# A change to a kernel

A Trainium2 kernel in raw Bass. Each change is traced through the code before it is run; then its result is given, and at the end why.

## The inputs

The reference program's inputs, by name, type and shape:

~~~text
L0_attn_x: float32 [16, 256, 128]
L0_attn_Wq: float32 [128, 128]
L0_attn_bq: float32 [128]
L0_attn_Wk: float32 [128, 128]
L0_attn_bk: float32 [128]
L0_attn_Wv: float32 [128, 128]
L0_attn_bv: float32 [128]
L0_attn_Wo: float32 [128, 128]
L0_attn_bo: float32 [128]
L0_ffn_norm1_w: float32 [128]
L0_ffn_norm2_w: float32 [128]
L0_ffn_wq: float32 [128, 128]
L0_ffn_wk: float32 [128, 128]
L0_ffn_wv: float32 [128, 128]
L0_ffn_wo: float32 [128, 128]
L0_ffn_router_w: float32 [128, 8]
L0_ffn_sh_gate: float32 [128, 256]
L0_ffn_sh_up: float32 [128, 256]
L0_ffn_sh_down: float32 [256, 128]
L0_ffn_e_gate: float32 [8, 128, 256]
L0_ffn_e_up: float32 [8, 128, 256]
L0_ffn_e_down: float32 [8, 256, 128]
L1_attn_W: float32 [400, 128]
L1_ffn_router_w: float32 [8, 128]
L1_ffn_router_b: float32 [8]
L1_ffn_experts_inter: float32 [7, 128, 512]
L1_ffn_experts_out: float32 [7, 512, 128]
~~~

## The kernel

This version passes the check below. Parts that the changes do not touch are left out, as marked.

~~~python
import functools
from collections import namedtuple
from contextlib import ExitStack
import concourse.bass as bass
from concourse import mybir
import numpy as np
F32 = mybir.dt.float32
F16 = mybir.dt.float16
BF16 = mybir.dt.bfloat16
I32 = mybir.dt.int32
U32 = mybir.dt.uint32
ALU = mybir.AluOpType
ACT = mybir.ActivationFunctionType
AX = mybir.AxisListType
ds = bass.ds
P = 128
NB, S, D = 16, 256, 128
NT = NB * S
NTILE = NT // P
# ... lines 20 to 22 left out
NE = 8
F0 = 256
F1 = 512
# ... lines 26 to 31 left out
C_IDENT = 0
# ... lines 33 to 35 left out
C_COL = C_AFTER + P
K_QUERY, K_KEY = 0, 1
# ... lines 38 to 68 left out
        self.eng, self.sem, self.per, self.b, self.k = eng, sem, per, b, 0
# ... lines 70 to 80 left out
class Choice:
# ... lines 82 to 93 left out
        self.two = sb("two", [P, NTILE], F32)
        self.gap = sb("gap", [P, NTILE], F32)
    def step(self, dve, lk, cst, part, k):
# ... lines 97 to 102 left out
        one, two, gap = self.one[:, part], self.two[:, part], self.gap[:, part]
# ... lines 104 to 148 left out
class Region:
    def __init__(self, nc, at, end):
        self.nc, self.at, self.end = nc, -(-at // 32) * 32, end
    def __call__(self, name, shape, dt):
        size = WIDTH[dt]
        for n in shape[1:]:
            size *= n
        tile = self.nc.alloc_sbuf_tensor_at(name, shape, dt, offset=self.at)
        self.at += -(-size // 32) * 32
        assert self.at <= self.end, (name, self.at, self.end)
        return tile
SOFT_STEPS = 2 * NB
SOFT_BYTES = 34 * 1024
WEIGHTED_BYTES = 12 * 6 * P * 4
# ... lines 163 to 171 left out
def soft_layers(nc, region, take, X, XB, cst, QK, Vx, weights, experts, split, arriving, loaded, w, cstb, dram):
# ... lines 173 to 175 left out
    with ExitStack() as ctx:
        def sb(name, shape, dt):
            return region(f"{name}S", shape, dt)
        def pb(name, shape, dt):
            return ctx.enter_context(nc.psum_tensor(f"{name}S", shape, dt))
        def sem(name):
            return take(f"{name}S")
# ... lines 183 to 190 left out
        half = sb("half", [P, 2, TC], F32)
# ... lines 192 to 198 left out
        PT = sb("PT", [P, NPT, TC * S], F32)
# ... lines 200 to 236 left out
        def bank(name):
# ... lines 238 to 286 left out
        def gpsimd(pool, guests):
            pool.memset(half[:], -0.5).then_inc(s_half, 1)
# ... lines 289 to 308 left out
            def residual(b):
                pool.wait_ge(s_pve, b + 1)
                pool.tensor_tensor(prs[:], pve[:], half[:, 0, :], ALU.pow).then_inc(s_prs, 1)
# ... lines 312 to 318 left out
                pool.tensor_tensor(xt, xt, tmp[:], ALU.add).then_inc(s_post, 1)
# ... lines 320 to 354 left out
        def turned_out(act, t):
            reach(act, full["YT"], t + 1)
            reach(act, full["PR"], t)
            act.activation(ynT[:], bank("YT")[:, 0:S], ACT.Copy).then_inc(free["YT"], 1)
# ... lines 359 to 363 left out
        def scalar(act, guests):
            def shifts(t, a):
# ... lines 366 to 368 left out
                act.activation(nm[:, a, :], bank(name)[0:8, 0:S], ACT.Copy, scale=-1.0).then_inc(free[name], 1)
            def turned_in(t):
                reach(act, full["T"], t + 1)
                reach(act, full["V"], t)
                act.activation(yT[:], bank("T")[:, 0:S], ACT.Copy).then_inc(free["T"], 1)
# ... lines 374 to 446 left out
        def take_out(dve, t):
# ... lines 448 to 454 left out
            else:
                dve.wait_ge(s_y, t + 1)
                xt = XB[:, b * TC:b * TC + TC, :]
                dve.tensor_tensor(xt, xt, ps, ALU.add).then_inc(free["PR"], 1)
# ... lines 459 to 464 left out
        def vector(dve, guests):
            def moments(t):
# ... lines 467 to 472 left out
                for c in range(TC):
                    dve.bn_stats(stats[:, c, :], rows_of(X, b)[c]).then_inc(s_ln, 1)
# ... lines 475 to 483 left out
            def low(t):
                dve.wait_ge(s_hi, t + 1)
                ps = bank("QK").rearrange("p (a s) -> p a s", a=2)
                if t < NB:
                    for k, name in enumerate(("bq", "bk")):
                        last = dve.scalar_tensor_tensor(HL[:, t % 3, 2 * k + 1, :], ps[:, k, :],
                                                        weights[0][name][:, 0:1], HL[:, t % 3, 2 * k, :],
                                                        ALU.add, ALU.subtract)
# ... lines 492 to 494 left out
            def post_moments(b):
# ... lines 496 to 502 left out
                dve.tensor_scalar(pve[:], pmv[:, :, 1], EPS_LN, None, ALU.add).then_inc(s_pve, 1)
            def largest(t, n):
# ... lines 505 to 508 left out
                at = 2 * (2 * (u % 2) + n % 2) + u // 2 % 2
                dve.tensor_reduce(mxs[:, u // 4, :, at], score_ps[:, n % 2, :].rearrange("p (c s) -> p c s", c=TC),
                                  AX.X, ALU.max).then_inc(s_max, 1)
# ... lines 512 to 530 left out
        ident = cst[:, C_IDENT:C_IDENT + P]
        def bank_free(pe, name, t):
            at = held_before(name, t)
            if at is not None:
                pe.wait_ge(free[at[0]], at[1] + 1)
        def turn_out(pe, t, a):
# ... lines 537 to 539 left out
            for c in range(TC):
                for k in range(2):
                    o = (c * 2 + k) * P
                    last = pe.transpose(bank(name)[:, o:o + P], OS[:, a, k, c * P:(c + 1) * P], ident)
            last.then_inc(full[name], 1)
        def out_turn(pe, t):
            bank_free(pe, "YT", t)
            pe.wait_ge(free["OTb"], t + 1)
            for c in range(TC):
                last = pe.transpose(bank("YT")[:, c * P:(c + 1) * P], yn[:, c, :], ident)
            last.then_inc(full["YT"], 1)
        def out_project(pe, t):
            bank_free(pe, "PR", t)
            pe.wait_ge(free["YT"], t + 1)
            for c in range(TC):
                last = pe.matmul(bank("PR")[:, c * D:(c + 1) * D], ynT[:, c * P:(c + 1) * P],
                                 weights[t // NB]["wo"][:], start=True, stop=True)
# ... lines 557 to 580 left out
        def tensor(pe, guests):
            def transposes(t):
# ... lines 583 to 586 left out
                for c in range(TC):
                    last = pe.transpose(bank("T")[:, c * P:(c + 1) * P], y[:, c, :], ident)
                last.then_inc(full["T"], 1)
            def project(t):
# ... lines 591 to 594 left out
                for k, name in enumerate(("wq", "wk")):
                    last = pe.matmul(bank("QK")[:, k * S:(k + 1) * S], weights[t // NB][name][:], yT[:],
                                     start=True, stop=True)
                last.then_inc(full["QK"], 1)
            def values(t):
                bank_free(pe, "V", t)
                for c in range(TC):
                    last = pe.matmul(bank("V")[:, c * D:(c + 1) * D], yT[:, c * P:(c + 1) * P],
                                     weights[t // NB]["wv"][:], start=True, stop=True)
                last.then_inc(full["V"], 1)
            def shift_rows(t, a):
# ... lines 606 to 608 left out
                for c in range(TC):
                    last = pe.transpose(bank(name)[0:8, c * P:(c + 1) * P], mxs[:, a, c, :], ident)
# ... lines 611 to 682 left out
def power_layer(nc, low, weighted_in, top, take, X, cst, cstb, QK, Vx, w, Y, chosen, router, bias, yd, wi, wo, gated, dram):
    NU, NE, NA, NW, WD, WU = H // 2, 4, 4, 12, 4 * P, 6 * P
# ... lines 685 to 687 left out
    with ExitStack() as ctx:
        def sb(name, shape, dt):
            region = weighted_in if name == "PT" else top if name in ("yn", "tmp", "YT") else low
            return region(f"{name}P", shape, dt)
        def pb(name, banks):
            return ctx.enter_context(nc.psum_tensor(f"{name}P", [P, banks, 512], F32))
        def sem(name):
            return take(f"{name}P")
# ... lines 696 to 700 left out
        half = sb("half", [P, TC], F32)
# ... lines 702 to 717 left out
        PT = sb("PT", [P, NW, WU], F32)
# ... lines 719 to 735 left out
        YT = sb("YT", [P, S], F32)
# ... lines 737 to 781 left out
        def bank(name, t=NB):
# ... lines 783 to 812 left out
        def batch_rows(t):
            return [X[:, t * TC + c, :] for c in range(TC)]
        def sync(sp):
# ... lines 816 to 830 left out
            rows = yd.rearrange("(t p) d -> p t d", p=P)
# ... lines 832 to 840 left out
            for t in STEPS:
# ... lines 842 to 845 left out
                if EXPERTS + 2 <= t < 2 * EXPERTS + 2:
                    e = t - EXPERTS - 2
                    sp.dma_start(wo[:, e, :, :], dram["L1_ffn_experts_out"][e].rearrange("(c f) d -> f c d", f=P))\
# ... lines 849 to 857 left out
        def fixed_rows(pool, k):
            if k == 0:
                pool.memset(half[:], -0.5).then_inc(s_zero, 1)
                pool.memset(eps[:, 0:1], EPS_POW).then_inc(s_zero, 1)
                pool.memset(eps[:, 1:2], EPS_LN).then_inc(s_zero, 1)
            elif k < 5:
                role, a = divmod(k - 1, 2)
                at = C_COL + (K_QUERY, K_KEY)[role]
                pool.tensor_copy(M[:, a, :, role, :], cst[:, at:at + 1].unsqueeze(2).to_broadcast([P, NG, S]))\
# ... lines 867 to 876 left out
        def guest_gpsimd(pool, what, t):
            if what == "fixed":
                fixed_rows(pool, t)
            elif what == "root":
# ... lines 881 to 883 left out
                pool.tensor_tensor(rs[:], ve[:], half[:], ALU.pow).then_inc(s_rs, 2)
            else:
                normalized(pool, t, int(what[-1]))
        def gpsimd(pool, guests):
# ... lines 888 to 893 left out
            def residual(t):
                pool.wait_ge(s_tmp, 2 * t + 2)
                xt = X[:, t * TC:t * TC + TC, :]
                pool.tensor_tensor(xt, xt, tmp[:], ALU.add).then_inc(s_post, 1)
# ... lines 898 to 913 left out
        def turned_in(act, t):
            reach(act, full["T"], t + 1)
            reach(act, full["V"], t)
            act.activation(yT[:], bank("T")[:, 0:S], ACT.Copy).then_inc(free["T"], 1)
        def high(act, t):
            reach(act, full["QK"], t + 1)
            act.activation(HL[:, t % 3, 0:3:2, :], bank("QK").rearrange("p (a s) -> p a s", a=2), ACT.Copy)\
               .then_inc(s_hi, 1)
        def first_part(act, t):
            reach(act, full["CS"], t + 1)
            reach(act, s_m, 96 * t)
            act.activation(parts[:, 0, :], bank("CS", t)[0:H, 0:S], ACT.Copy).then_inc(s_part, 1)
        def guest_scalar(act, what, t):
            wide = bank("V").rearrange("p (c s) -> p c s", c=TC)
# ... lines 928 to 944 left out
            elif what == "CS":
                act.wait_ge(full["CS"], t + 1)
                act.activation(fac[:, t, :, :], bank("CS", t)[:, S:S + 2 * H].rearrange("p (a h) -> p a h", a=2),
# ... lines 948 to 952 left out
        def scalar(act, guests):
            def values(t):
                reach(act, full["V"], t + 1)
                reach(act, free["V"], t)
                wide = bank("V").rearrange("p (c s) -> p c s", c=TC)
# ... lines 958 to 978 left out
            def factors(t):
                reach(act, full["CS"], t + 1)
                reach(act, s_yn, t - 2)
                act.activation(fac[:, t % 3, :, :], bank("CS")[:, S:S + 2 * H].rearrange("p (a h) -> p a h", a=2),
# ... lines 983 to 995 left out
            def route_turned(t):
                act.wait_ge(full["RT"], t + 1)
                reach(act, full["RL"], t)
                act.activation(YT[:], bank("RT")[:, 0:S], ACT.Copy).then_inc(free["RT"], 1)
# ... lines 1000 to 1058 left out
        def low_parts(dve, t):
            dve.wait_ge(s_hi, t + 1)
            dve.tensor_tensor(HL[:, t % 3, 1:4:2, :], bank("QK").rearrange("p (a s) -> p a s", a=2),
                              HL[:, t % 3, 0:3:2, :], ALU.subtract).then_inc(free["QK"], 1)
        def decay_rows(dve, t):
            dve.wait_ge(s_part, t + 1)
            reach(dve, s_m, 96 * t)
            dve.tensor_tensor(rest[:], bank("CS", t)[0:H, 0:S], parts[:, 0, :], ALU.subtract).then_inc(free["CS"], 1)
# ... lines 1067 to 1070 left out
        def guest_vector(dve, what, t):
            if what == "moments":
                moments(dve, t)
                dve.wait_ge(s_ln, 4 * t + 4)
                dve.tensor_scalar(ve[:], mv[:, :, 1], EPS_LN, None, ALU.add).then_inc(s_ve, 1)
# ... lines 1076 to 1084 left out
        def vector(dve, guests):
            def log_gates(t):
                dve.wait_ge(s_ge, 4 * t + 4)
                reach(dve, full["CS"], t)
                x = bank("V").rearrange("p (c s) -> p c s", c=TC)[:, :, D:D + H]
# ... lines 1090 to 1103 left out
            def turned(name):
                return bank(name).rearrange("p (h r) -> p h r", r=32)
# ... lines 1106 to 1120 left out
            def normalize_late(t):
                dve.wait_ge(full["OT1"], t + 1)
                dve.wait_ge(free["OT2"], t + 1)
                dve.tensor_tensor(far[:], turned("OT1")[:, :, 0:DH + 1], far[:], ALU.add).then_inc(free["OT1"], 1)
# ... lines 1125 to 1154 left out
            def take_logits(t):
                dve.wait_ge(full["RL"], t + 1)
                dve.tensor_tensor(chosen.logits[:, t * TC:t * TC + TC, :],
                                  bank("RL")[:, S:S + TC * 8].rearrange("p (c e) -> p c e", c=TC),
                                  bias[:].unsqueeze(1).to_broadcast([P, TC, 8]), ALU.add).then_inc(free["RL"], 1)
# ... lines 1160 to 1207 left out
        ident = cst[:, C_IDENT:C_IDENT + P]
        def transposes(pe, t):
            pe.wait_ge(s_y, 2 * t + 2)
            for c in range(TC):
                last = pe.transpose(bank("T")[:, c * P:(c + 1) * P], y[:, c, :], ident)
            last.then_inc(full["T"], 1)
        def project(pe, t):
            pe.wait_ge(free["T"], t + 1)
            for k, name in enumerate(("wq", "wk")):
                last = pe.matmul(bank("QK")[:, k * S:(k + 1) * S], w[name][:], yT[:], start=True, stop=True)
            last.then_inc(full["QK"], 1)
        def values_in(pe, t):
            for c in range(TC):
                last = pe.matmul(bank("V")[:, c * S:c * S + D + H], yT[:, c * P:(c + 1) * P], w["wv"][:],
                                 start=True, stop=True)
            last.then_inc(full["V"], 1)
        def cumulate(pe, t):
            pe.wait_ge(s_lg if t < EARLY_CS else free["V"], t + 1)
            pe.matmul(bank("CS", t)[0:H, 0:S], lg[:, 0, :], cst[:, C_TRI:C_TRI + S], start=True, stop=False)
            pe.matmul(bank("CS", t)[0:H, P:S], lg[:, 1, :], cst[:, C_TRI:C_TRI + P], start=False, stop=True)
            heads = [lg[:, c, :].rearrange("p (j a k) -> p a j k", j=NJ, a=2) for c in range(TC)]
            pe.matmul(bank("CS", t)[:, S:S + H], cst[:, C_AFTER:C_AFTER + P], heads[0], start=True, stop=True)
            pe.matmul(bank("CS", t)[:, S + H:S + 2 * H], cst[:, C_TRI:C_TRI + P], heads[1], start=True, stop=True)\
              .then_inc(full["CS"], 1)
        def bank_free(pe, name, t):
            at = held_before(name, t)
            if at is not None:
                pe.wait_ge(free[at[0]], at[1] + 1)
# ... lines 1236 to 1247 left out
        def tensor(pe, guests):
            def turn_out(t, a):
                name = f"OT{a}"
                pe.wait_ge(s_os, NG * t + NG)
                for g in range(NG):
                    last = pe.transpose(bank(name)[:, g * P:(g + 1) * P], OS[:, t % 2, a, g, :], ident)
                last.then_inc(full[name], 1)
            def route_turn(t):
                pe.wait_ge(s_Y, t + 1)
                for c in range(TC):
                    last = pe.transpose(bank("RT")[:, c * P:(c + 1) * P], Y[:, t * TC + c, :], ident)
                last.then_inc(full["RT"], 1)
            def route_score(t):
                pe.wait_ge(free["RT"], t + 1)
                for c in range(TC):
                    last = pe.matmul(bank("RL")[:, S + c * 8:S + c * 8 + 8], YT[:, c * P:(c + 1) * P], router[:],
# ... lines 1264 to 1378 left out
def load_weights(nc, region, take, cst, arriving, X, QK, Vx, w, weights, dram):
    with ExitStack() as ctx:
        def sem(name):
            return take(name)
        names = ["wq0", "wk0", "wv0", "wo0", "wq2", "wk2", "wv2"]
        rows = region("rows", [P, len(names), D], F32)
        gates = region("gates", [H + NE, D], F32)
        bias_v = region("bias_v", [P, 1], F32)
        bias_o = region("bias_o", [1, D], F32)
        bias_r = region("bias_r", [1, NE], F32)
        spread_v = region("spread_v", [P, P], F32)
        ones = region("ones", [NJ, NG, S], F16)
# ... lines 1391 to 1399 left out
        def sync(sp):
# ... lines 1401 to 1403 left out
            for k, (at, to) in enumerate(zip(arriving.CHUNKS, arriving.CHUNKS[1:])):
                sp.dma_start(X[:, at:to, :], xt[:, at:to, :]).then_inc(arriving.s_x[k], 16)
# ... lines 1406 to 1410 left out
            sp.dma_start(weights[1]["wo"][:], dram["L0_ffn_wo"]).then_inc(arriving.s_flat, 16)
# ... lines 1412 to 1437 left out
        def bias_tensor(pe):
            pe.wait_ge(s_spread, 1)
            pe.matmul(turned[:, 0, 0:D], spread_v[:], weights[0]["wo"][:], start=True, stop=False)
# ... lines 1441 to 1444 left out
        def vector(dve):
            for k, name in enumerate(("wq", "wk", "wv", "wo")):
# ... lines 1447 to 1468 left out
def route(nc, region, cst, chosen, idx_in, idx_out, pick, noop, yd, od):
    T, LATE, BY_ACT, QUAD = NTILE, slice(NTILE - 2 * TC, NTILE), 17, NTILE // 4
    with ExitStack() as ctx:
        take = semaphores(nc, ctx)
        def sb(name, shape, dt=F32):
            return region(f"t{name}1", shape, dt)
        def sem(name):
            return take(f"t{name}1")
        sel, m, one, two, mask = chosen.sel, chosen.m, chosen.one, chosen.two, chosen.mask
# ... lines 1478 to 1497 left out
        both = sb("both", [P, 2, T, NE])
        at = sb("at", [P, 2 * T])
# ... lines 1500 to 1515 left out
        def _(dve):
# ... lines 1517 to 1527 left out
            lk(dve.tensor_reduce(at[:], both[:].rearrange("p c t e -> p (c t) e"), AX.X, ALU.add))
            lk(dve.tensor_copy(whole[:], at[:]))
# ... lines 1530 to 1547 left out
            lk(dve.tensor_tensor(two[:], sel[:, 1, :, NE - 1], m[:, 1, :], ALU.mult))
            lk(dve.tensor_tensor(noop[:], one[:], two[:], ALU.add))
            dve.wait_ge(s_p, 2)
            lk(dve.tensor_copy(who[:].rearrange("p a n -> p (a n)"), ps[:, 1, 0:2 * NSLOT]))
            lk(dve.tensor_scalar(empty[:], who[:, 0, :], 0.0, cst[:, C_TRASH:C_TRASH + 1], ALU.is_equal, ALU.mult),
               dve.tensor_scalar(late[:], who[:, 0, :], T + 0.5, -float(NT), ALU.is_gt, ALU.mult),
               dve.tensor_scalar(pick[:, :, 0], who[:, 0, :], T + 0.5, None, ALU.is_lt),
               dve.tensor_scalar(pick[:, :, 1], who[:, 0, :], T + 0.5, None, ALU.is_gt),
               dve.scalar_tensor_tensor(number[:], who[:, 0, :], float(P), who[:, 1, :], ALU.mult, ALU.add))
            lk(dve.scalar_tensor_tensor(to[:, 0, :], number[:], -float(P), empty[:], ALU.add, ALU.add))
            lk(dve.tensor_tensor(to[:, 1, :], to[:, 0, :], late[:], ALU.add))
            lk(dve.tensor_copy(idx_out[:], to[:, 0, :]),
               dve.tensor_scalar(idx_in[:], to[:, 1, :], float(NT - 1), None, ALU.min))
        @block.gpsimd
        def _(pool):
# ... lines 1563 to 1567 left out
            for a in range(2):
                pool.tensor_tensor(pair[:, :, a, :], fours[:, :, a, 0, :], fours[:, :, a, 1, :], ALU.add).then_inc(s_made, 1)
            pool.wait_ge(s_made, 5)
            pool.tensor_tensor(quad[:], pair[:, :, 0, :], pair[:, :, 1, :], ALU.add).then_inc(s_made, 1)
# ... lines 1572 to 1596 left out
        def _(sp):
# ... lines 1598 to 1602 left out
            sp.dma_start(yd.rearrange("(t p) d -> p t d", p=P)[:, :, D:D + 2], weight[:]).then_inc(s_clear, 16)
# ... lines 1604 to 1640 left out
CAP = NT // NE
NSLOT = CAP * (NE - 1) // P
Gated = namedtuple("Gated", "gpsimd scalar vector tensor head_gpsimd head_scalar head_vector head_tensor "
                   "drain_gpsimd drain_scalar drain_vector drain_tensor turn_ps "
                   "s_route s_sg s_prod s_hid s_down s_acc routed")
def gated_layer(nc, region, take, X, XB, cst, cstb, split, norm, router, soft):
    NBLK, TB, EX, FC = 8, 4, NE + 1, F0 // P
    NQ = EX * FC
    PARTS = ((0, 0), (0, 1), (1, 0))
    NSG, NPROD, NHID = 3, 4, 4
    STEPS, UNITS, EXPERTS = range(NBLK), NBLK * NQ, NBLK * EX
    with ExitStack() as ctx:
        def sb(name, shape, dt=F32):
            return region(f"g{name}", shape, dt)
        def sem(name):
            return take(f"g{name}")
        gate_w, up_w = (split[:, k, :, :].rearrange("p l (e f) -> p l e f", e=EX) for k in range(2))
        down_w = split[:, 2, :, :].rearrange("p l (e c d) -> p l e c d", e=EX, c=FC)
# ... lines 1659 to 1675 left out
        two = sb("two", [P, TB])
# ... lines 1677 to 1680 left out
        hid = sb("hid", [P, NHID, 2, FC, 512], F16)
# ... lines 1682 to 1686 left out
        half = sb("half", [P, TB])
        tmp = sb("tmp", [P, TB, D])
        turn_ps = ctx.enter_context(nc.psum_tensor("gturn_ps", [P, 512], F32))
# ... lines 1690 to 1697 left out
        s_turn = sem("s_turn")
# ... lines 1699 to 1714 left out
        s_res = sem("s_res")
# ... lines 1716 to 1721 left out
        def unit(n):
            return n // FC % EX, n % FC
        def in_root(pool, t):
            pool.wait_ge(s_ive, t + 1)
            reach(pool, s_y, t)
            pool.tensor_tensor(irs[:], ive[:], half[:], ALU.pow).then_inc(s_irs, 1)
        def head_gpsimd(pool):
            pool.memset(half[:], -0.5).then_inc(s_half, 1)
            pool.wait_ge(s_half, 1)
            in_root(pool, 0)
        def out_root(pool, t):
            pool.wait_ge(s_ve, t + 1)
            reach(pool, s_res, t)
            pool.tensor_tensor(rs[:], ve[:], half[:], ALU.pow).then_inc(s_rs, 1)
        def low(pool, n):
            e, c = unit(n)
            pool.wait_ge(s_high, n + 1)
            pool.tensor_tensor(hid[:, n // FC % NHID, 1, c, :], prod[:, n % NPROD, :], hid[:, n // FC % NHID, 0, c, :],
# ... lines 1740 to 1756 left out
        ident = cst[:, C_IDENT:C_IDENT + P]
        def turn(pe, t):
# ... lines 1759 to 1762 left out
            for c in range(TB):
                last = pe.transpose(turn_ps[:, c * P:(c + 1) * P], y[:, c, :], ident)
            last.then_inc(s_turn, 1)
        def score(pe, t):
            pe.wait_ge(s_lo, t + 1)
            for c in range(TB):
                for k, (lw, lh) in enumerate(PARTS):
                    last = pe.matmul(turn_ps[:, c * NE:(c + 1) * NE], hT[:, t % 2, lh, c * P:(c + 1) * P],
# ... lines 1771 to 1779 left out
        def down(pe, x):
            pe.wait_ge(s_hid, FC * (x + 1))
# ... lines 1782 to 1784 left out
            for t in range(TB):
                for c in range(FC):
                    for k, (lh, lw) in enumerate(PARTS):
                        last = pe.matmul(down_ps[:, x % 2, t * D:(t + 1) * D],
                                         hid[:, x % NHID, lh, c, t * P:(t + 1) * P], down_w[:, lw, x % EX, c, :],
                                         start=(c == 0 and k == 0), stop=(c == FC - 1 and k == 2))
# ... lines 1791 to 1793 left out
        def tensor(pe, guests):
# ... lines 1795 to 1814 left out
            for t in STEPS:
                for q in range(NQ):
# ... lines 1817 to 1820 left out
                    if n % FC == 1 and n // FC >= 2:
                        down(pe, n // FC - 2)
# ... lines 1823 to 1827 left out
        def scaled(act, t):
            act.wait_ge(s_irs, t + 1)
            reach(act, s_turn, t)
# ... lines 1831 to 1833 left out
        def turned(act, t):
            if t == 0:
                act.wait_ge(soft.s_late, 8)
            act.wait_ge(s_turn, t + 1)
            reach(act, s_up, NQ * (t - 1))
            act.activation(hT[:, t % 2, 0, :], turn_ps[:], ACT.Copy, scale=norm[:, 0:1]).then_inc(s_hi, 1)
# ... lines 1840 to 1849 left out
        def high(act, n):
            e, c = unit(n)
            act.wait_ge(s_prod, n + 1)
            reach(act, s_down, n // FC - NHID + 1)
            act.activation(hid[:, n // FC % NHID, 0, c, :], prod[:, n % NPROD, :], ACT.Copy).then_inc(s_high, 1)
        def drain_scalar(act):
            high(act, UNITS - 1)
        def scalar(act, guests):
            def tanh_of_spread(t):
                act.wait_ge(s_route, ROUTE * t + SPREAD_OF)
                act.activation(two[:], one[:], ACT.Tanh, scale=0.5).then_inc(s_tanh, 1)
# ... lines 1861 to 1885 left out
        def in_moments(dve, t, parts=(0, 1)):
# ... lines 1887 to 1890 left out
            if 1 in parts:
# ... lines 1892 to 1894 left out
                dve.scalar_tensor_tensor(ive[:], isq[:], EPS_RMS, imv[:, :, 1], ALU.add, ALU.add).then_inc(s_ive, 1)
        def in_low(dve, t):
            dve.wait_ge(s_hi, t + 1)
            dve.scalar_tensor_tensor(hT[:, t % 2, 1, :], turn_ps[:], norm[:, 0:1], hT[:, t % 2, 0, :],
                                     ALU.mult, ALU.subtract).then_inc(s_lo, 1)
        def route(dve, t, part):
            pri = cst[:, C_PRI:C_PRI + NE].unsqueeze(1).to_broadcast(c8)
            lk = Link(dve, s_route, ROUTE, t)
            if part == 0:
                dve.wait_ge(s_logits, t + 1)
                lk(dve.tensor_scalar(lg[:].rearrange("p c e -> p (c e)"), turn_ps[:, 0:TB * NE], 1.0 / LIFT, None,
                                     ALU.mult))
                lk(dve.tensor_reduce(m[:, 0, :], lg[:], AX.X, ALU.max))
                lk(dve.tensor_tensor(pr[:], lg[:], wide(m[:, 0, :]), ALU.subtract))
                lk(dve.tensor_scalar(sc[:], pr[:], 0.0, None, ALU.is_equal))
            elif part == 1:
                lk.skip_to(4)
                lk(dve.tensor_tensor(sc[:], sc[:], pri, ALU.mult))
                lk(dve.tensor_reduce(two[:], sc[:], AX.X, ALU.max))
                lk(dve.tensor_tensor(sel[:, 0, :, :], sc[:], wide(two[:]), ALU.is_equal))
                lk(dve.scalar_tensor_tensor(p2[:].rearrange("p t e -> p (t e)"),
                                            sel[:, 0, :, :].rearrange("p t e -> p (t e)"), MASKED,
                                            pr[:].rearrange("p t e -> p (t e)"), ALU.mult, ALU.add))
                lk(dve.tensor_reduce(m[:, 1, :], p2[:], AX.X, ALU.max))
            elif part == 2:
# ... lines 1920 to 1922 left out
                lk(dve.tensor_reduce(two[:], sc[:], AX.X, ALU.max))
                lk(dve.tensor_tensor(sel[:, 1, :, :], sc[:], wide(two[:]), ALU.is_equal))
            elif part == 3:
                dve.wait_ge(s_tanh, 2 * t + 1)
                lk.skip_to(13)
                lk(dve.tensor_scalar(odds[:], th[:], -1.0, 1.0, ALU.mult, ALU.add))
                lk(dve.reciprocal(odds[:], odds[:]))
                lk(dve.tensor_scalar(odds[:], odds[:], 2.0, -1.0, ALU.mult, ALU.add))
                lk(dve.tensor_tensor(sc[:], odds[:], sel[:, 1, :, :], ALU.mult))
                lk(dve.tensor_reduce(total[:], odds[:], AX.X, ALU.add))
            elif part == 4:
                lk.skip_to(18)
                lk(dve.tensor_reduce(one[:], sc[:], AX.X, ALU.add))
                lk(dve.tensor_scalar(one[:], one[:], -1.0, 1.0, ALU.mult, ALU.add))
                lk(dve.reciprocal(total[:], total[:]))
                lk(dve.tensor_tensor(one[:], one[:], total[:], ALU.mult))
            else:
# ... lines 1940 to 1943 left out
                lk(dve.tensor_scalar(m[:, 0, :], two[:], half_of, half_of, ALU.mult, ALU.add))
                lk(dve.tensor_scalar(m[:, 1, :], two[:], -half_of, half_of, ALU.mult, ALU.add))
                lk(dve.tensor_tensor(sc[:], sel[:, 0, :, :], wide(m[:, 0, :]), ALU.mult))
                lk(dve.tensor_tensor(p2[:], sel[:, 1, :, :], wide(m[:, 1, :]), ALU.mult))
                lk(dve.tensor_tensor(comb[:, t % 2, :, :], sc[:], p2[:], ALU.add))
# ... lines 1949 to 1956 left out
        def add(dve, x):
# ... lines 1958 to 1960 left out
            if which == 2:
                reach(dve, s_res, b)
            for t in range(TB):
# ... lines 1964 to 1966 left out
                last = dve.scalar_tensor_tensor(acc[:, x % 3, t, :], d, by, before, ALU.mult, ALU.add)
            last.then_inc(s_acc, 1)
        def norm_moments(dve, t):
# ... lines 1970 to 1974 left out
            dve.tensor_scalar(ve[:], mv[:, :, 1], EPS_LN, None, ALU.add).then_inc(s_ve, 1)
        def norm_apply(dve, t, pieces=range(TB)):
# ... lines 1977 to 1983 left out
            xt = X[:, t * TB:t * TB + TB, :]
            dve.tensor_tensor(xt, xt, tmp[:], ALU.add).then_inc(s_res, 1)
        def drain_vector(dve, k):
            if k < 3:
                add(dve, EXPERTS - 3 + k)
# ... lines 1989 to 1992 left out
        def vector(dve, guests):
# ... lines 1994 to 1998 left out
            for t in STEPS:
                for q in range(NQ):
# ... lines 2001 to 2006 left out
                    if n % FC == 0 and n // FC >= 3:
                        add(dve, n // FC - 3)
# ... lines 2009 to 2017 left out
                        route(dve, t + 1, 0)
                    if 13 < q < 18 and has(t + 1) and t + 1 > 0:
                        route(dve, t + 1, q - 13)
                    if q == 2 and has(t) and t > 0:
                        route(dve, t, 5)
                    guests.get((t, q), nobody)()
        return Gated(gpsimd, scalar, vector, tensor, head_gpsimd, head_scalar, head_vector, head_tensor,
# ... lines 2025 to 2031 stand in the diff
        def sb(name, shape, dt=F32):
            return region(f"c{name}", shape, dt)
        def sem(name):
# ... lines 2035 to 2061 stand in the diff
        s_sum = sem("s_sum")
        s_rs = sem("s_rs")
        s_x = sem("s_x")
        s_nm = sem("s_nm")
        s_f = sem("s_f")
        s_n = sem("s_n")
        s_out = sem("s_out")
# ... lines 2069 to 2076 stand in the diff
                    sp.dma_start(got[:, c, n * TB:(n + 1) * TB, :], rows[c, :, n * TB:(n + 1) * TB, :])\
                      .then_inc(s_got[n], 16)
            ot = out.rearrange("b (c p) d -> p (b c) d", p=P)
            for n in range(NBLK):
                sp.wait_ge(s_x, n + 1)
                sp.dma_start(ot[:, TB * n:TB * n + TB, :], X[:, TB * n:TB * n + TB, :]).then_inc(s_out, 16)
            sp.wait_ge(s_out, 16 * NBLK)
        @block.gpsimd
# ... lines 2085 to 2126 stand in the diff
                for c in range(FC):
                    if e >= 1:
                        pe.wait_ge(s_hid, FC * (e - 1) + c + 1)
                    pe.matmul(hid_ps[:, c, :], wi[:, e, c * P:(c + 1) * P], xT[:, e % 2, :], start=True, stop=True)\
# ... lines 2131 to 2143 stand in the diff
            turn(0)
            for e in range(NX):
                up(e)
                if e + 1 < NX:
                    turn(e + 1)
                if e >= 1:
                    down(e - 1)
            down(NX - 1)
            def passed(n):
# ... lines 2153 to 2159 stand in the diff
                pe.wait_ge(s_got[n], 32)
                for c in range(2):
                    part = got[:, c, TB * n:TB * n + TB, :].rearrange("p t d -> p (t d)")
                    last = pe.matmul(ps[:, n, :], ident, part, start=False, stop=(c == 1))
                last.then_inc(s_sum, 1)
            pe.wait_ge(s_xT, NX)
# ... lines 2166 to 2172 stand in the diff
        @block.scalar
        def _(act):
            for e in range(NX):
                act.wait_ge(s_turn, e + 1)
                if e >= 2:
                    act.wait_ge(s_hp, FC * (e - 1))
                act.activation(xT[:, e % 2, :], turn_ps[:, e % 2, :], ACT.Copy).then_inc(s_xT, 1)
# ... lines 2180 to 2186 stand in the diff
                act.wait_ge(s_n, 2 * TB * (n + 1))
                if n >= 1:
                    act.wait_ge(s_rs, 2 * n)
                act.activation(lv[:], mv[:, part, 1], ACT.Ln, bias=eps[:, 0:1]).then_inc(s_rs, 1)
                act.wait_ge(s_rs, 2 * n + 1)
                act.activation(rs[:, part], lv[:], ACT.Exp, scale=-0.5).then_inc(s_rs, 1)
            def apply(n):
                act.wait_ge(s_nm, n + 1)
# ... lines 2195 to 2197 left out
                                          scale=rs[:, a:a + 1])
                last.then_inc(s_f, 1)
            act.wait_ge(s_ready, 1)
            for n in range(NBLK):
                root(n)
                if n >= 1:
                    apply(n - 1)
            apply(NBLK - 1)
# ... lines 2206 to 2227 stand in the diff
            slot_weights(0)
            for e in range(NX):
                if e + 1 < NX:
                    slot_weights(e + 1)
                scale(e)
                pass_through(e)
            def shift(n):
                dve.wait_ge(s_rs, 2 * n + 2)
# ... lines 2236 to 2248 left out
def build(nc, dram, out):
    with ExitStack() as ctx:
        def sb(name, shape, dt):
            return ctx.enter_context(nc.sbuf_tensor(name, shape, dt))
        X = sb("X", [P, NTILE, D], F32)
# ... lines 2254 to 2259 left out
        for n in range(3):
            a = {"wq": sb(f"wq_{n}", [P, D], F32), "wk": sb(f"wk_{n}", [P, D], F32),
                 "wv": sb(f"wv_{n}", [P, D + (H if n == 2 else 0)], F32)}
            if n < 2:
                a["wo"] = sb(f"wo_{n}", [P, D], F32)
# ... lines 2265 to 2270 left out
        with ExitStack() as c1:
            take = semaphores(nc, c1)
            region = Region(nc, nc.sbuf_base, nc.sbuf_usable_end)
            first = region.at
            split = region("split", [P, 3, 2, (NE + 1) * F0], F16)
            arriving = Arriving(region, take)
            front = region.at
            experts = region("experts", [P, 3, NE + 1, F0], F32)
            back = region.at + SOFT_BYTES
            load = load_weights(nc, Region(nc, back, region.end), take, cst, arriving, X, QK, Vx, w, weights, dram)
            soft = soft_layers(nc, region, take, X, XB, cst, QK, Vx, weights, experts, split, arriving, load, w, cstb,
                               dram)
            assert region.at <= back
            after_soft = Region(nc, back, region.end)
            gated = gated_layer(nc, after_soft, take, X, XB, cst, cstb, split, w["norm2"], w["router0"], soft)
            over_split = Region(nc, first, front)
            wi = over_split("wi", [P, NE - 1, F1], F32)
            wo = over_split("wo", [P, NE - 1, F1 // P, D], F32)
            weighted_in = Region(nc, back, back + WEIGHTED_BYTES)
            chosen = Choice(Region(nc, weighted_in.end, region.end))
            yd = nc.dram_tensor("tokens", [NT, D + 2], F32).ap()
            od = nc.dram_tensor("expert_outputs", [2 * NT + P, D], F32).ap()
            power = power_layer(nc, Region(nc, front, back), weighted_in, Region(nc, after_soft.at, region.end), take, X,
                                cst, cstb, QK, Vx, weights[2], XB, chosen, w["router1"], w["bias1"], yd, wi, wo, gated,
# ... lines 2295 to 2356 left out
                soft.tensor(pe, guests)
                gated.tensor(pe, {(6, 14): guest("T", 0), (6, 16): guest("QK", 0), (7, 1): guest("V", 0),
                                  (7, 3): guest("T", 1), (7, 4): guest("QK", 1), (7, 6): guest("V", 1),
                                  (7, 12): guest("CS", 0), (7, 15): guest("CS", 1)})
                power.tensor(pe, {(-1, 7): lambda: gated.drain_tensor(pe, 0), (0, 1): lambda: gated.drain_tensor(pe, 1)})
        region = Region(nc, front, back + WEIGHTED_BYTES)
        idx_in = region("idx_in", [P, NSLOT], U32)
        idx_out = region("idx_out", [P, NSLOT], U32)
# ... lines 2365 to 2371 stand in the diff
    import concourse.bacc as _bacc
    from concourse import mybir as _mybir
    from concourse.bass_utils import run_bass_kernel_spmd as _run
    nc = _bacc.Bacc("TRN2", target_bir_lowering=False, num_devices=1)
    arrays, dram = {}, {}
    for name, a in list(inputs.items()) + [("constants", constant_table())]:
        a = _np.ascontiguousarray(a)
        arrays[f"in_{name}_dram"] = a
# ... lines 2380 to 2384 left out
~~~

## The check

Each version is built for the chip and then run in the instruction-level simulator with its race detector on. The run must end, and the outputs must be finite and agree with the reference within bounds. A version can fail by a data race, a semaphore race, a deadlock, NaN or inf, wrong values, a read of memory that it has not written, or a refusal by the build. The simulator fills memory that was never written with NaN and refuses most reads of bytes that still belong to an earlier tile. The race detector takes semaphore waits and drains, with what follows from them, as order. Queue order serves between TensorE's matmuls and transposes, except in the row-tile case below; on another engine it does not order a compute instruction's write after an earlier compute instruction's read, whatever the distance. It also counts as data races, when nothing orders them, two engines on one PSUM bank and 32-partition quadrant, reads included; two matmuls from different row tiles of one tiling mode into one bank and quadrant; and two Pool instructions in which different Q7 cores both read or both write the same 16 partitions, the cores being counted from each operand's start partition. A wait on an engine's compute instruction covers its earlier compute instructions. Most reads of SBUF or PSUM bytes last written under another tensor's name are refused, padding included.

## Change 1, to the kernel above

~~~diff
--- before.py
+++ after.py
@@ -2025,7 +2025,7 @@
                      drain_gpsimd, drain_scalar, drain_vector, drain_tensor, turn_ps,
                      s_route, s_sg, s_prod, s_hid, s_down, s_acc, ROUTE * (NBLK - 1) + 1)
 def capped_mixture(nc, region, idx_in, idx_out, pick, noop, xe, Y, X, cst, cstb, wi, wo, out, yd, od):
-    NX, TB, FC = NE - 1, CAP // P, F1 // P
+    NX, TB, FC, AHEAD = NE - 1, CAP // P, F1 // P, 5
     NBLK = NTILE // TB
     with ExitStack() as ctx:
         take = semaphores(nc, ctx)
@@ -2035,27 +2035,27 @@
             return take(f"c{name}")
         xT = sb("xT", [P, 2, CAP])
         hid = sb("hid", [P, 2, FC, CAP])
-        res = sb("res", [P, 2, TB, D])
+        res = sb("res", [P, NX, TB, D])
         got = sb("got", [P, 2, NTILE, D])
         stats = sb("stats", [P, NTILE, 6])
         mv = sb("mv", [P, NTILE, 2])
         rs = sb("rs", [P, NTILE])
         nm = sb("nm", [P, NTILE])
         two = sb("two", [P, TB, 2])
-        slot_w = sb("slot_w", [P, 2, TB])
+        slot_w = sb("slot_w", [P, NX, TB])
         lv = sb("lv", [P, TB])
         eps = sb("eps", [P, 1])
         ps = ctx.enter_context(nc.psum_tensor("cps", [P, 8, 512], F32))
         turn_ps, hid_ps, out_ps = ps[:, 0:2, :], ps[:, 2:6, :], ps[:, 6:8, :]
         s_ready = sem("s_ready")
-        s_xe = [sem(f"s_xe{k}") for k in range(3)]
+        s_xe = [sem(f"s_xe{e}") for e in range(NX)]
         s_turn = sem("s_turn")
         s_xT = sem("s_xT")
         s_hp = sem("s_hp")
         s_hid = sem("s_hid")
         s_op = sem("s_op")
         s_res = sem("s_res")
-        s_sent = [sem(f"s_sent{k}") for k in range(2)]
+        s_sent = sem("s_sent")
         s_got = [sem(f"s_got{k}") for k in range(NBLK)]
         s_pass = sem("s_pass")
         s_two = sem("s_two")
@@ -2069,8 +2069,7 @@
         block = ctx.enter_context(nc.Block())
         @block.sync
         def _(sp):
-            sp.wait_ge(s_sent[0], 16 * TB * 4)
-            sp.wait_ge(s_sent[1], 16 * TB * 3)
+            sp.wait_ge(s_sent, 16 * TB * NX)
             rows = od[0:2 * NT, :].rearrange("(c t p) d -> c p t d", c=2, p=P)
             for n in range(NBLK):
                 for c in range(2):
@@ -2085,42 +2084,38 @@
         def _(pool):
             pool.memset(eps[:], EPS_LN).then_inc(s_ready, 1)
             def gather(e):
-                if e >= 3:
-                    pool.wait_ge(s_turn, e - 2)
-                    pool.wait_ge(s_two, 2 * (e - 3) + 1)
                 for c in range(TB):
                     t = e * TB + c
-                    pool.indirect_dma_start(xe[:, e % 3, c, :], None, yd,
-                                            bass.IndirectOffsetOnAxis(ap=idx_in[:, t:t + 1], axis=0)).then_inc(s_xe[e % 3], 16)
+                    pool.indirect_dma_start(xe[:, e, c, :], None, yd,
+                                            bass.IndirectOffsetOnAxis(ap=idx_in[:, t:t + 1], axis=0)).then_inc(s_xe[e], 16)
             def scatter(e):
-                pool.wait_ge(s_res, e + 1)
                 for c in range(TB):
                     t = e * TB + c
+                    pool.wait_ge(s_res, t + 1)
                     pool.indirect_dma_start(od, bass.IndirectOffsetOnAxis(ap=idx_out[:, t:t + 1], axis=0),
-                                            res[:, e % 2, c, :], None)\
-                        .then_inc(s_sent[e % 2], 16)
+                                            res[:, e, c, :], None)\
+                        .then_inc(s_sent, 16)
             def residual(n):
                 pool.wait_ge(s_f, n + 1)
                 part = slice(TB * n, TB * n + TB)
                 pool.tensor_tensor(X[:, part, :], X[:, part, :], Y[:, part, :], ALU.add).then_inc(s_x, 1)
-            gather(0)
-            gather(1)
-            gather(2)
+            for e in range(AHEAD):
+                gather(e)
             for e in range(NX):
-                if e + 3 < NX:
-                    gather(e + 3)
                 scatter(e)
+                if e + AHEAD < NX:
+                    gather(e + AHEAD)
             for n in range(NBLK):
                 residual(n)
         @block.tensor
         def _(pe):
             ident = cst[:, C_IDENT:C_IDENT + P]
             def turn(e):
-                pe.wait_ge(s_xe[e % 3], 16 * TB * (e // 3 + 1))
+                pe.wait_ge(s_xe[e], 16 * TB)
                 if e >= 2:
                     pe.wait_ge(s_xT, e - 1)
                 for c in range(TB):
-                    last = pe.transpose(turn_ps[:, e % 2, c * P:(c + 1) * P], xe[:, e % 3, c, 0:D], ident)
+                    last = pe.transpose(turn_ps[:, e % 2, c * P:(c + 1) * P], xe[:, e, c, 0:D], ident)
                 last.then_inc(s_turn, 1)
             def up(e):
                 pe.wait_ge(s_xT, e + 1)
@@ -2131,13 +2126,13 @@
                       .then_inc(s_hp, 1)
             def down(e):
                 pe.wait_ge(s_hid, FC * (e + 1))
-                if e >= 2:
-                    pe.wait_ge(s_res, e - 1)
                 for t in range(TB):
+                    if e >= 2:
+                        pe.wait_ge(s_res, TB * (e - 2) + t + 1)
                     for c in range(FC):
                         last = pe.matmul(out_ps[:, e % 2, t * D:(t + 1) * D], hid[:, e % 2, c, t * P:(t + 1) * P],
                                          wo[:, e, c, :], start=(c == 0), stop=(c == FC - 1))
-                last.then_inc(s_op, 1)
+                    last.then_inc(s_op, 1)
             for _ in range(24):
                 pe.matmul(hid_ps[:, 0, :], cstb[:, 0:P], cstb[:, P:2 * P].unsqueeze(1).to_broadcast([P, 4, P]),
                           start=True, stop=True)
@@ -2153,7 +2148,7 @@
                 if 2 <= n < 6:
                     pe.wait_ge(s_hid, FC * (NX - 1) + n - 1)
                 if n >= 6:
-                    pe.wait_ge(s_res, NX - 1 if n % 2 != (NX - 1) % 2 else NX)
+                    pe.wait_ge(s_res, TB * (NX - 1 if n % 2 != (NX - 1) % 2 else NX))
                 part = Y[:, TB * n:TB * n + TB, :].rearrange("p t d -> p (t d)")
                 pe.matmul(ps[:, n, :], ident, part, start=True, stop=False)
             def gathered(n):
@@ -2166,7 +2161,7 @@
             pe.wait_ge(s_pass, NTILE)
             for n in range(NBLK):
                 if n == NBLK // 2:
-                    pe.wait_ge(s_sent[0], 16 * TB * 4)
+                    pe.wait_ge(s_sent, 16 * TB * NX)
                 passed(n)
             for n in range(NBLK):
                 gathered(n)
@@ -2180,7 +2175,7 @@
                 for c in range(FC):
                     act.wait_ge(s_hp, FC * e + c + 1)
                     if e >= 2:
-                        act.wait_ge(s_op, e - 1)
+                        act.wait_ge(s_op, TB * (e - 1))
                     act.activation(hid[:, e % 2, c, :], hid_ps[:, c, :], ACT.Relu).then_inc(s_hid, 1)
             def root(n):
                 part = slice(TB * n, TB * n + TB)
@@ -2206,22 +2201,19 @@
         @block.vector
         def _(dve):
             def slot_weights(e):
-                dve.wait_ge(s_xe[e % 3], 16 * TB * (e // 3 + 1))
+                dve.wait_ge(s_xe[e], 16 * TB)
                 if e >= 1:
                     dve.wait_ge(s_two, 2 * e)
-                dve.tensor_tensor(two[:], xe[:, e % 3, :, D:D + 2], pick[:, TB * e:TB * e + TB, :], ALU.mult)\
+                dve.tensor_tensor(two[:], xe[:, e, :, D:D + 2], pick[:, TB * e:TB * e + TB, :], ALU.mult)\
                    .then_inc(s_two, 1)
                 dve.wait_ge(s_two, 2 * e + 1)
-                dve.tensor_reduce(slot_w[:, e % 2, :], two[:], AX.X, ALU.add).then_inc(s_two, 1)
+                dve.tensor_reduce(slot_w[:, e, :], two[:], AX.X, ALU.add).then_inc(s_two, 1)
             def scale(e):
-                dve.wait_ge(s_op, e + 1)
                 dve.wait_ge(s_two, 2 * e + 2)
-                if e >= 2:
-                    dve.wait_ge(s_sent[e % 2], 16 * TB * (e // 2))
                 for c in range(TB):
-                    last = dve.tensor_scalar(res[:, e % 2, c, :], out_ps[:, e % 2, c * D:(c + 1) * D],
-                                             slot_w[:, e % 2, c:c + 1], None, ALU.mult)
-                last.then_inc(s_res, 1)
+                    dve.wait_ge(s_op, TB * e + c + 1)
+                    dve.tensor_scalar(res[:, e, c, :], out_ps[:, e % 2, c * D:(c + 1) * D],
+                                      slot_w[:, e, c:c + 1], None, ALU.mult).then_inc(s_res, 1)
             def pass_through(e):
                 for t in range(5 * e, min(NTILE, 5 * e + 5)):
                     dve.tensor_scalar(Y[:, t, :], Y[:, t, :], noop[:, t:t + 1], None, ALU.mult).then_inc(s_pass, 1)
@@ -2365,7 +2357,8 @@
         pick = region("pick", [P, NSLOT, 2], F32)
         noop = region("noop", [P, NTILE], F32)
         route(nc, Region(nc, region.at, region.end), cst, chosen, idx_in, idx_out, pick, noop, yd, od)
-        xe = region("xe", [P, 3, CAP // P, D + 2], F32)
+        region = Region(nc, region.at, nc.sbuf_usable_end)
+        xe = region("xe", [P, NE - 1, CAP // P, D + 2], F32)
         capped_mixture(nc, region, idx_in, idx_out, pick, noop, xe, XB, X, cst, cstb, wi, wo, out, yd, od)
 def kernel(**inputs):
     import numpy as _np
~~~

### Trace

1. Hunks in order.
   - Signature: adds `AHEAD` = 5. NX = 7, CAP = 4096/8 = 512, TB = 4, FC = 4, NBLK = 8.
   - Buffers: `res` goes from 2 to 7 slots, and `slot_w` from 2 to 7.
   - Semaphores: `s_xe` becomes seven, one per expert. `s_sent` becomes one.
   - sync: waits for `s_sent` at 16·4·7 = 448.
   - Pool: the `gather` waits on `s_turn` and `s_two` go, `xe` is indexed by `e`, and `scatter` waits per tile on `s_res`. Five gathers are issued first, and the rest follow scatters.
   - PE `turn`: new `s_xe[e]` wait and `xe` index.
   - PE `down`: the `s_res` wait moves inside the `t` loop, and `s_op` is incremented once per `t`.
   - PE `passed`: `s_res` target times TB. The wait at n = 4 is now on `s_sent` at 448.
   - ACT: `s_op` target times TB.
   - DVE: `slot_weights` uses new indices. `scale` waits for `s_op` per tile and increments `s_res` per tile, and its `s_sent` wait is gone.
   - `build`: the region's end moves to `nc.sbuf_usable_end`, and `xe` gets 7 slots.

2. Space. Does the growth fit? `xe` is 7·4·130·4 = 14560 bytes (was 6240), `res` is 7·4·512 = 14336 (was 4096), and `slot_w` is 112. `got` is 32768, `hid` 16384, `xT` 4096, and the small tiles come to about 2 KiB. The sum is near 84 KB. Even the old extent from `front` held experts (27648) + SOFT_BYTES (34816) + WEIGHTED_BYTES (36864) = 99328 bytes, and the new end is further out. It fits.

3. Does the longer region run over something live? Above `weighted_in.end` lies `chosen`, which `route` reads. The new tiles are used only in `capped_mixture`, which comes after `route`. `wi` and `wo` lie in `Region(nc, first, front)`, below this region. X and XB come from `nc.sbuf_tensor`, outside it. `idx_in`, `idx_out`, `pick` and `noop` are allocated earlier in the same region. How the route block closes is left out, but `xe` starts at the same address as before. No live tile is overlaid.

4. Gathers. `gather(e)` sends four DMAs, each adding 16 to `s_xe[e]`, for a total of 64. `turn(e)` and `slot_weights(e)` wait for `16 * TB` = 64, the full total, so a partial count cannot pass. The removed waits protected reuse of `xe[e % 3]`. Each slot is now written once, for e = 0 to 6, so there is no reuse left to guard.

5. Scatters. Scatter DMA t = 4e + c waits for `s_res >= t + 1`. DVE increments `s_res` once per (e, c) in the same order, so t = 0 needs 1 and t = 27 needs 28. The old `s_sent[e % 2]` wait guarded `res` reuse, and seven slots remove that need. Readers of `s_sent` wait only for 448 = 28·16, the complete sum. The DMA page's warning about sharing a semaphore between flights concerns intermediate counts, and none is waited for.

6. Deadlock? Pool runs gathers 0-4, scatter(0), gather(5), scatter(1), gather(6), scatter(2) and so on. PE's order is turn 0, up 0, turn 1, up 1, turn 2, down 0, up 2, and so on. DVE `scale(0)` needs s_op 1..4 from down(0), which needs only early gathers. gather(5) needs scatter(0), and DVE asks for `s_xe[5]` in `slot_weights(5)` during trip e = 4, after scale(0) to scale(3). `turn(5)` follows down(2). gather(6) needs scale(1), which is also earlier. At the end, PE's wait at n = 4 for 448 needs scatter(6), which needs scale(6), and that follows down(6), already issued. No cycle forms.

7. Rescaled counts. ACT before writing `hid[e % 2]` waits for `s_op >= 4(e-1)`, the end of down(e-2): e = 2 gives 4, e = 6 gives 20. These are right. `passed(6)` writes bank 6, last used by expert 6, and waits for 4·7 = 28. `passed(7)` writes bank 7, last used by expert 5, and waits for 24. Both are right.

8. `slot_w[:, e, :]` is written by the reduce whose increment brings `s_two` to 2e + 2, and `scale(e)` waits for that. `two` is rewritten only after `s_two >= 2e`. This is ordered.

9. `down` against `scale`. PSUM `ps` is `[P, 8, 512]` F32, so each middle index is one 2 KiB bank. `out_ps = ps[:, 6:8, :]`, so `out_ps[:, 0, :]` is exactly bank 6, and its four 128-column tiles share it. For e = 0, t = 0, PE writes columns 0-127 and `last.then_inc(s_op, 1)` brings s_op to 1. It goes straight on to t = 1, because `if e >= 2` skips any wait, and writes columns 128-255 of bank 6. DVE for c = 0 runs `dve.wait_ge(s_op, TB * e + c + 1)`, that is 1, then reads `out_ps[:, 0, 0:128]`, also bank 6, on all 128 partitions. Does anything order this read against the matmuls of t = 1, 2 and 3? Those increment s_op to 2, 3 and 4, which the read does not wait for, and PE waits for nothing from DVE. The columns are disjoint, but the Trainium skill's PSUM page says any two engines on one bank and quadrant collide even at disjoint columns. The check counts that pair too.

10. Middle trip, e = 2 (bank 6 again). At t = 0, PE waits for `s_res >= TB * 0 + 0 + 1` = 1, so it may overwrite columns 0-127 while DVE still reads c = 1..3 of expert 0 from bank 6. Program order makes this unlikely in time, since up(2), turn(3), down(1) and up(3) lie between, but no wait orders the two. The old code had one `s_op` increment after all four tiles and one `s_res` wait before any write, which kept bank use exclusive. Last trip, e = 6: the same collision within the expert as at e = 0.

11. Does another wait happen to cover it? Before `scale(0)`, DVE waits on `s_two` and, through `slot_weights(1)`, on `s_xe[1]`. Neither implies that down(0) t = 3 has finished. The unordered pair therefore exists for every expert.

12. Weighing. Space, semaphore totals, slot reuse and progress all close. The per-tile handoff in bank 6 or 7 leaves a PE write and a DVE read in one bank and quadrant unordered, first at expert 0. Nothing found earlier in the run competes with it. The forecast is a data race by PSUM bank conflict.

Verdict before the run: it fails with a data race (chance of passing: 3 in 100).

### Result

The version failed with a data race.

~~~text
PsumBankConflict: PSUM bank conflict (core 0): DVE READ(cps) and the earlier PE WRITE(cps) both use PSUM bank 6, partitions 0-31, and nothing orders them: the earlier instruction is PE instruction #9278 and engine DVE is only synchronized with PE instructions through #9268.
Prior Instruction I-26327 :  PE Matmult out=[dt.float32@cps_set+3456:[[4096, 128], [1, 128]]] in=[dt.float32@wo_112_set+128:[[3584, 128], [1, 128]], dt.float32@chid_25994_set+896:[[4096, 128], [1, 128]]] start_tensor_calc=False stop_tensor_calc=False tile_size=(128, 128) tile_position=(0, 0) 
Current Instruction I-26752 : DVE TensorScalarPtr wait:S[cs_op]>=1 out=[dt.float32@cres_25995_set:[[3584, 128], [1, 128]]] in=[dt.float32@cps_set+3072:[[4096, 128], [1, 128]], dt.float32@cslot_w_26002_set:[[28, 128], [1, 1]]] op0=AluOpType.mult reverse0=False op1=AluOpType.bypass reverse1=False apply_transpose=False is_tensor_scalar_addr=False is_scalar_tensor_tensor=False is_tensor_tensor_scan=False negate_second_output=False  update:S[cs_res]++1
~~~

## Trying a fix

Step 9 found it: DVE reads `cps`+3072 (bank 6) after `S[cs_op]>=1`, ordered only through PE #9268, while #9278 at +3456 is tile t = 3. Step 10 adds the reverse side. Both sides need whole-bank handoffs; scatters can keep per-tile `s_res`.

~~~diff
--- before.py
+++ after.py
@@ -2127,7 +2127,7 @@
             def down(e):
                 pe.wait_ge(s_hid, FC * (e + 1))
+                if e >= 2:
+                    pe.wait_ge(s_res, TB * (e - 1))
                 for t in range(TB):
-                    if e >= 2:
-                        pe.wait_ge(s_res, TB * (e - 2) + t + 1)
                     for c in range(FC):
                         last = pe.matmul(out_ps[:, e % 2, t * D:(t + 1) * D], hid[:, e % 2, c, t * P:(t + 1) * P],
@@ -2211,6 +2211,6 @@
             def scale(e):
                 dve.wait_ge(s_two, 2 * e + 2)
+                dve.wait_ge(s_op, TB * (e + 1))
                 for c in range(TB):
-                    dve.wait_ge(s_op, TB * e + c + 1)
                     dve.tensor_scalar(res[:, e, c, :], out_ps[:, e % 2, c * D:(c + 1) * D],
                                       slot_w[:, e, c:c + 1], None, ALU.mult).then_inc(s_res, 1)
~~~

`scale(e)` now starts after all four tiles of `down(e)`, and `down(e)` starts after all four reads by `scale(e - 2)`, so banks 6 and 7 have one user at a time. The targets reach 28 for `s_op` and 20 for `s_res`, and no wait cycle forms. The remaining risk is a hidden fault in the deeper gathers, the single `s_sent` or the wider region; those totals and orders close, so a pass is likely. Chance of passing: 88 in 100.

The patched version passed the check.

The run confirms that the two whole-bank waits, together, satisfy the check; neither hunk was tried alone, the message shows only the DVE side, and the patched version was not run on a chip. It cures the fault and gives up only the overlap of `down` and `scale` within one bank. The scatters stay per tile. No wait now uses the intermediate `s_op` counts, so one increment per expert would serve if the waits on `s_op` were counted in experts again.

## Why change 1 failed

The rule is in the check and in the Trainium skill's PSUM page: two engines on one bank and quadrant must be ordered, even at disjoint columns. Before the change, one `s_op` increment followed all four tiles, and one `s_res` wait preceded the first write. On a chip the accesses would do harm if they overlapped in time: the page reports error 1004 and wrong data.

The trace in hindsight. Step 9 decided it. The byte sums, the 448 total, the `passed` targets of 28 and 24 and the PE order were recounted and hold.

Step 3 takes XB's allocation from lines left out; only X is printed.

Step 10 named a second fault, the overwriting of a bank that DVE may still read at e = 2. The message does not report it. The patched version lacks it, since `down` waits for `TB * (e - 1)`, which is 4 there. The patch leaves the larger region, the five early gathers and the single `s_sent` as the change made them, so the doubts on those close for the simulator.

To carry over. When a PSUM handoff is split from one semaphore increment per bank to one per tile, check which bank the next tile is written to. Disjoint columns do not let the reader start while TensorE still writes that bank and quadrant.
